# Reworked tail: leftover feature rows for the fourth block, reordered block epilogues, and a two-step closing with the last bank split in half

A Trainium2 kernel in raw Bass, reviewed for correctness before it was run.

## The reference

~~~python
import numpy as np
import jax
import jax.numpy as jnp
def _softmax(x, axis=-1):
    return jax.nn.softmax(x, axis=axis)
def _gelu(x):
    return jax.nn.gelu(x, approximate=True)
def _silu(x):
    return jax.nn.silu(x)
def _sigmoid(x):
    return jax.nn.sigmoid(x)
def _layernorm(x, axis=-1, eps=1e-05):
    m = jnp.mean(x, axis=axis, keepdims=True)
    v = jnp.var(x, axis=axis, keepdims=True)
    return (x - m) / jnp.sqrt(v + eps)
def _scatter_add(tgt, idx, src, axis=0):
    return tgt.at[idx].add(src)
def _segment_sum(src, seg, n):
    return jax.ops.segment_sum(src, seg, n)
kernel_name = 'mk_rec_standalone_d1_rec_r8_2b2dd8'
def setup_inputs(seed: int=0):
    np.random.seed(seed)
    _w = jnp.asarray
    def _rec_inputs():
        import jax
        import jax.numpy as jnp
        _rk = jax.random.key(seed)
        r_features = jax.random.uniform(jax.random.fold_in(_rk, 1), (1024, 2, 5128), jnp.float32, 0.0, 1)
        r_stm = 0.00782532 + 1.00527 * jax.random.normal(jax.random.fold_in(_rk, 2), (1024, 2, 1), jnp.float32)
        return (r_features, r_stm)
    r_features, r_stm = _rec_inputs()
    def _L0_rec_setup():
        import jax, jax.numpy as jnp
        import numpy as np
        B, P, NUM_FEATURES, M = (512, 2, 5128, 512)
        key = jax.random.key(seed)
        ks = jax.random.split(key, 8)
        return {'features': jax.random.uniform(ks[0], (B, P, NUM_FEATURES), dtype=jnp.float32), 'stm': jax.random.normal(ks[1], (B, P, 1), dtype=jnp.float32), 'W_ft': jax.random.normal(ks[2], (M, NUM_FEATURES), dtype=jnp.float32) * 0.01, 'b_ft': jax.random.normal(ks[3], (M,), dtype=jnp.float32) * 0.01, 'W1': jax.random.normal(ks[4], (32, 2 * M), dtype=jnp.float32) * 0.05, 'b1': jax.random.normal(ks[5], (32,), dtype=jnp.float32) * 0.05, 'W2': jax.random.normal(ks[6], (1, 32), dtype=jnp.float32) * 0.1, 'b2': jax.random.normal(ks[7], (1,), dtype=jnp.float32) * 0.1}
    _L0_rec_all = _L0_rec_setup()
    _L0_rec_in = {k: v for k, v in _L0_rec_all.items() if k in ('W_ft', 'b_ft', 'W1', 'b1', 'W2', 'b2')}
    del _L0_rec_all
    return {'r_features': r_features, 'r_stm': r_stm, 'L0_rec_W_ft': _L0_rec_in['W_ft'], 'L0_rec_b_ft': _L0_rec_in['b_ft'], 'L0_rec_W1': _L0_rec_in['W1'], 'L0_rec_b1': _L0_rec_in['b1'], 'L0_rec_W2': _L0_rec_in['W2'], 'L0_rec_b2': _L0_rec_in['b2']}
def reference(r_features, r_stm, L0_rec_W_ft, L0_rec_b_ft, L0_rec_W1, L0_rec_b1, L0_rec_W2, L0_rec_b2):
    import jax
    import jax.numpy as jnp
    def _L0_rec_ref(features, stm, W_ft, b_ft, W1, b1, W2, b2):
        import jax, jax.numpy as jnp
        import numpy as np
        B, P, NUM_FEATURES, M = (512, 2, 5128, 512)
        w = jnp.einsum('bpf,mf->bpm', features, W_ft) + b_ft
        accumulator = stm * w
        l1_x = jnp.clip(accumulator, 0.0, 1.0).reshape(features.shape[0], -1)
        l2_x = jnp.clip(l1_x @ W1.T + b1, 0.0, 1.0)
        return l2_x @ W2.T + b2
    y = _L0_rec_ref(r_features, r_stm, L0_rec_W_ft, L0_rec_b_ft, L0_rec_W1, L0_rec_b1, L0_rec_W2, L0_rec_b2)
    return y
_drawn_inputs = setup_inputs
def setup_inputs(seed=0):
    import zlib
    import numpy as np
    out = dict(_drawn_inputs(seed))
    spreads = {}
    factors = {'L0_rec_b_ft': 2.797}
    for name, (base, spread) in spreads.items():
        noise = np.random.default_rng([zlib.crc32(name.encode()), seed]).standard_normal(out[name].shape)
        drawn = base * np.exp(spread * noise) if base else spread * noise
        out[name] = jnp.asarray(drawn.astype(out[name].dtype))
    for name, factor in factors.items():
        out[name] = (out[name] * factor).astype(out[name].dtype)
    return out
~~~

## The kernel before

This version passed the check below.

~~~python
from contextlib import ExitStack
import concourse.bass as bass
from concourse import mybir
F32 = mybir.dt.float32
F32R = mybir.dt.float32r
ALU = mybir.AluOpType
ACT = mybir.ActivationFunctionType
P = 128
BANK = 512
WARM_UP = 22
K_PAIRS = 20
COLS = 1024
MH = 256
PASSES = 3
STEPS = PASSES * K_PAIRS + K_PAIRS // 2
STAGED = 4
OPEN = 12
RAW = 6
RAW_HOME = 4
HI = 3
OPEN_HALVES = ((0, 0), (1, 0), (2, 0), (0, 1), (3, 0), (1, 1), (2, 1), (3, 1)) + tuple(
    (g, pos) for g in range(STAGED, OPEN) for pos in range(2))
TURN = 2 * K_PAIRS
LATE_S2 = STAGED
HALVES = (((0, 0, 0), (1, 1, 4)), ((1, 1, 0), (0, 0, 4)), ((1, 0, 0), (0, 1, 4)), ((0, 0, 0), (1, 1, 0)))
def pass_of(g):
    f = min(g // K_PAIRS, PASSES)
    return f, g - f * K_PAIRS
def feature_net(nc, x_p, w_p, x_rest, w_rest, stm, b_ft, w1_t, b1, w2_t, b2, out):
    L1 = w1_t.shape[2]
    Q = P // L1
    QB = BANK // Q
    M = 2 * MH
    UT = M // P
    PERSP = COLS // BANK
    KT1 = PERSP * UT
    R = 8
    ctx = ExitStack()
    with ctx:
        base = (nc.sbuf_base + 63) // 64 * 64
        place = [base]
        def sb(name, shape, dt=F32, at=None):
            nbytes = 4
            for n in shape[1:]:
                nbytes *= n
            offset = place[0] if at is None else at
            if at is None:
                place[0] += (nbytes + 63) // 64 * 64
            return nc.alloc_sbuf_tensor_at(name, shape, dt, offset=offset)
        def sem(name):
            return ctx.enter_context(nc.semaphore(name))
        CST = 2 * RAW_HOME
        TST = CST + 4
        KEPT = 2 * RAW
        OUT = TST + 8
        xs_at = place[0]
        xs = sb("xs", [P, TST + K_PAIRS, COLS])
        x_lo = [sb("x_lo_home", [P, CST, COLS], F32R, at=xs_at),
                sb("x_lo_early", [P, 4, COLS], F32R, at=xs_at + 4 * CST * COLS),
                sb("x_lo_late", [P, 4, COLS], F32R, at=xs_at + 4 * TST * COLS)]
        ws_at = place[0]
        ws = sb("ws", [P, KEPT + K_PAIRS, MH])
        w_lo = sb("w_lo", [P, RAW, 2, MH], F32R, at=ws_at)
        x_hi = sb("x_hi", [P, HI, 2, COLS], F32R)
        w_hi = sb("w_hi", [P, HI, 2, MH], F32R)
        c_at = place[0]
        c_early = sb("c_early", [P, 2, 2 * COLS])
        c_late = sb("c_late", [P, 2, 2 * COLS], at=xs_at + 4 * CST * COLS)
        c_all = [c_early[:, 0, :], c_early[:, 1, :], c_late[:, 0, :], c_late[:, 1, :]]
        open_x = sb("open_x", [P, STAGED, COLS], at=c_at)
        xr_raw = sb("xr_raw", [P, 2, COLS], at=c_at)
        wr_raw = sb("wr_raw", [P, 3, MH], at=c_at + 8 * COLS)
        xr_low = sb("xr_low", [P, 2, COLS], F32R, at=c_at)
        wr_low = sb("wr_low", [P, 3, MH], F32R, at=c_at + 8 * COLS)
        xr_at = place[0]
        xr = sb("xr", [P, 2, COLS], F32R)
        open_w = sb("open_w", [P, STAGED, MH], at=xr_at)
        wr = sb("wr", [P, 3, MH], F32R)
        stm_at = xs_at + 4 * (TST + 4) * COLS
        stm_all = sb("stm_all", [P, 2, COLS], at=stm_at)
        part = sb("part", [P, 2, BANK], at=stm_at + 8 * COLS)
        hid = sb("hid", [P, 2, QB], at=stm_at + 12 * COLS)
        res = sb("res", [Q, 2, QB], at=stm_at + 13 * COLS)
        b_ft_col = sb("b_ft_col", [P, UT])
        w1_sb = sb("w1_sb", [P, KT1, L1])
        b1_col = sb("b1_col", [P, 1])
        add_up = sb("add_up", [P, L1])
        w2_diag = sb("w2_diag", [P, Q])
        b2_col = sb("b2_col", [Q, 1])
        idle = sb("idle", [P, BANK // 2], mybir.dt.bfloat16)
        sums = ctx.enter_context(nc.psum_tensor("sums", [P, 8, BANK], F32))
        x_loaded = [sem(f"x_loaded{j}") for j in range(RAW)]
        w_loaded = [sem(f"w_loaded{j}") for j in range(RAW)]
        t_loaded = [sem(f"t_loaded{j}") for j in range(RAW)]
        s_loaded = [sem(f"s_loaded{j}") for j in range(RAW)]
        open_w_loaded = [sem(f"open_w_loaded{j}") for j in range(STAGED)]
        open_x_loaded = [sem(f"open_x_loaded{j}") for j in range(STAGED + 1)]
        open_hi = sem("open_hi")
        open_lo = sem("open_lo")
        a_done = sem("a_done")
        x_sum = sem("x_sum")
        w_sum = sem("w_sum")
        s_kept = sem("s_kept")
        x_hi_ready = sem("x_hi_ready")
        w_hi_ready = sem("w_hi_ready")
        x_lo_ready = sem("x_lo_ready")
        w_lo_ready = sem("w_lo_ready")
        step_done = sem("step_done")
        bank_full = sem("bank_full")
        drained = sem("drained")
        seeded = sem("seeded")
        idle_zeroed = sem("idle_zeroed")
        rest_loaded = sem("rest_loaded")
        rest_hi = sem("rest_hi")
        rest_signed = sem("rest_signed")
        rest_low = sem("rest_low")
        rest_ready = sem("rest_ready")
        const_zeroed = sem("const_zeroed")
        add_up_built = sem("add_up_built")
        b_loaded = sem("b_loaded")
        head_loaded = sem("head_loaded")
        stm_loaded = sem("stm_loaded")
        c_sum = sem("c_sum")
        act_ready = sem("act_ready")
        last_sum = sem("last_sum")
        l1_full = sem("l1_full")
        part_ready = sem("part_ready")
        l1_summed = sem("l1_summed")
        hid_ready = sem("hid_ready")
        l2_full = sem("l2_full")
        res_ready = sem("res_ready")
        stored = sem("stored")
        REST_DMAS = P // (2 * R) + Q
        HEAD_DMAS = 2 + 2 * Q
        def slot(g):
            return g % RAW if g < TURN else (g - TURN) % RAW
        def raw_x(g):
            n = slot(g)
            if n < RAW_HOME:
                return 2 * n
            return (CST if g < TURN else TST) + 2 * (n - RAW_HOME)
        def raw_w(g):
            return 2 * slot(g)
        def x_pair(g):
            f, k = pass_of(g)
            i = raw_x(g)
            j = TST + k if f < 2 else i + 1
            return xs[:, i:j + 1:j - i, :]
        def low_x(g):
            n = slot(g)
            if n < RAW_HOME:
                return x_lo[0][:, 2 * n:2 * n + 2, :]
            n = 2 * (n - RAW_HOME)
            return x_lo[1 if g < TURN else 2][:, n:n + 2, :]
        def w_pair(g):
            f, k = pass_of(g)
            i = raw_w(g)
            j = KEPT + k if f == 1 else i + 1
            return ws[:, i:j + 1:j - i, :]
        def loads_x(g):
            f, _ = pass_of(g)
            return 0 if g < STAGED else 2 if f == PASSES else 1
        def loads_w(g):
            f, _ = pass_of(g)
            return 2 if f == PASSES else 1
        def x_count(g):
            return 16 * sum(loads_x(i) for i in range(g + 1) if slot(i) == slot(g))
        def w_count(g):
            return 16 * sum(loads_w(i) for i in range(g + 1) if slot(i) == slot(g))
        def t_count(k):
            return 16 * (k // RAW + 1)
        def later(g):
            return g - OPEN + 1
        def pieces(g, pos):
            if (g, pos) == (0, 0) or (g < STAGED and pos == 1):
                return (0, BANK), (BANK, COLS)
            return ((0, COLS),)
        def halves_before(n):
            return sum(1 + len(pieces(*half)) for half in OPEN_HALVES[:n])
        def x_sums(g):
            return g + 1 + min(g + 1, STAGED)
        def kept_count(g):
            f, k = pass_of(g)
            if f == 0:
                return max(g + 1 - LATE_S2, 0)
            return K_PAIRS - LATE_S2 + k + 1 if f == 1 and k < LATE_S2 else K_PAIRS
        block = ctx.enter_context(nc.Block())
        @block.sync
        def _(sp):
            sp.dma_start(open_x[:, 0, 0:BANK], x_p[0, :, 0, 0:BANK]).then_inc(open_x_loaded[0], 16)
            sp.dma_start(open_x[:, 0, BANK:COLS], x_p[0, :, 0, BANK:COLS]).then_inc(open_x_loaded[STAGED], 16)
            for g, pos in OPEN_HALVES[1:2 * STAGED]:
                if pos == 0:
                    if g > 1:
                        sp.dma_start(open_w[:, g, :], w_p[g, :, 0, :]).then_inc(open_w_loaded[g], 16)
                    sp.dma_start(open_x[:, g, :], x_p[g, :, 0, :]).then_inc(open_x_loaded[g], 16)
                else:
                    sp.dma_start(ws[:, raw_w(g) + 1, :], w_p[g, :, 1, :]).then_inc(w_loaded[g], 16)
                    sp.dma_start(ws[:, KEPT + g, :], w_p[g, :, 2, :]).then_inc(s_loaded[g], 16)
                    sp.dma_start(xs[:, TST + g, :], x_p[g, :, 1, :]).then_inc(t_loaded[g], 16)
            for g in range(STAGED, STEPS):
                f, k = pass_of(g)
                if g in (TURN + RAW_HOME, TURN + RAW_HOME + 1):
                    sp.wait_ge(x_sum, x_sums(TURN + 2 * (g - TURN - RAW_HOME) + 1))
                elif TURN <= g < TURN + RAW_HOME:
                    sp.wait_ge(step_done, g - RAW_HOME + 1)
                elif g >= RAW:
                    sp.wait_ge(step_done, g - RAW + 1)
                i, j, n = raw_w(g), raw_x(g), slot(g)
                if f == 0:
                    sp.dma_start(ws[:, i:i + 2, :], w_p[k, :, 0:2, :]).then_inc(w_loaded[n], 16)
                    sp.dma_start(ws[:, KEPT + k, :], w_p[k, :, 2, :]).then_inc(s_loaded[n], 16)
                    sp.dma_start(xs[:, j, :], x_p[k, :, 0, :]).then_inc(x_loaded[n], 16)
                    sp.dma_start(xs[:, TST + k, :], x_p[k, :, 1, :]).then_inc(t_loaded[n], 16)
                elif f == 1:
                    sp.dma_start(ws[:, i:i + 2, :], w_p[k, :, 0:2, :]).then_inc(w_loaded[n], 16)
                    sp.dma_start(xs[:, j:j + 2, :], x_p[k, :, 1:3, :]).then_inc(x_loaded[n], 16)
                elif f == 2:
                    sp.dma_start(ws[:, i:i + 2, :], w_p[k, :, 2:4, :]).then_inc(w_loaded[n], 16)
                    sp.dma_start(xs[:, j:j + 2, :], x_p[k, :, 2:4, :]).then_inc(x_loaded[n], 16)
                else:
                    for pos in range(2):
                        sp.dma_start(ws[:, i + pos, :], w_p[2 * k + pos, :, 3, :]).then_inc(w_loaded[n], 16)
                        sp.dma_start(xs[:, j + pos, :], x_p[2 * k + pos, :, 3, :]).then_inc(x_loaded[n], 16)
                if g == TURN + 10:
                    sp.wait_ge(x_sum, x_sums(TURN + 5))
                    sp.dma_start(stm_all[:, :, :].rearrange("p h n -> p (h n)"),
                                 stm.rearrange("(a n) -> a n", a=1).broadcast_to([P, 2 * COLS]))\
                        .then_inc(stm_loaded, 16)
            for n, h in enumerate((1, 0)):
                sp.wait_ge(res_ready, n + 1)
                sp.dma_start(out.rearrange("(h q n) -> h q n", h=2, q=Q)[h], res[:, h, :]).then_inc(stored, 16)
            sp.wait_ge(stored, 32)
        @block.gpsimd
        def _(pool):
            pool.memset(add_up[:, :], 0.0).then_inc(add_up_built, 1)
            pool.memset(b1_col[:, :], 0.0).then_inc(const_zeroed, 1)
            pool.memset(w2_diag[:, :], 0.0).then_inc(const_zeroed, 1)
            for g in range(P // L1):
                pool.wait_ge(add_up_built, g + 1)
                pool.affine_select(out=add_up[:, :], in_=add_up[:, :], compare_op=ALU.not_equal, fill=1.0,
                                   base=-L1 * g, pattern=[[-1, L1]], channel_multiplier=1)\
                    .then_inc(add_up_built, 1)
            pool.wait_ge(step_done, 9)
            pool.dma_start(b_ft_col[:, :], b_ft).then_inc(b_loaded, 16)
            pool.dma_start(xr_raw[:, :, :], x_rest).then_inc(rest_loaded, 16)
            pool.dma_start(wr_raw[:, 0:2, :], w_rest).then_inc(rest_loaded, 16)
            pool.dma_start(w1_sb[:, :, :], w1_t).then_inc(head_loaded, 16)
            pool.wait_ge(const_zeroed, 2)
            pool.dma_start(b1_col[0:L1, :], b1).then_inc(head_loaded, 16)
            for q in range(Q):
                pool.dma_start(w2_diag[q * L1:(q + 1) * L1, q:q + 1], w2_t).then_inc(head_loaded, 16)
                pool.dma_start(b2_col[q:q + 1, :], b2).then_inc(head_loaded, 16)
            pool.wait_ge(rest_low, 1)
            for q in range(2 * R, P, 4 * R):
                pool.dma_start(wr[q:q + 2 * R, :, :].bitcast(F32), wr_low[q:q + 2 * R, :, :].bitcast(F32))\
                    .then_inc(rest_ready, 16)
            pool.wait_ge(rest_low, 2)
            for q in range(R, P, 2 * R):
                pool.dma_start(xr[q:q + R, :, :].bitcast(F32), xr_low[q:q + R, :, :].bitcast(F32))\
                    .then_inc(rest_ready, 16)
        @block.scalar
        def _(sc):
            def open_half(n, g, pos):
                if g >= HI:
                    sc.wait_ge(step_done if pos else a_done, g - HI + 1)
                if pos == 0 and g < STAGED:
                    sc.wait_ge(open_w_loaded[g], 16)
                    nc.scalar.activation(w_hi[:, g % HI, 0, :], open_w[:, g, :], ACT.Copy).then_inc(open_hi, 1)
                    sc.wait_ge(open_x_loaded[g], 16)
                    for i, (a, b) in enumerate(pieces(g, 0)):
                        if i:
                            sc.wait_ge(open_x_loaded[STAGED], 16)
                        nc.scalar.activation(x_hi[:, g % HI, 0, a:b], open_x[:, g, a:b], ACT.Copy).then_inc(open_hi, 1)
                elif pos == 0:
                    sc.wait_ge(w_loaded[slot(g)], w_count(g))
                    nc.scalar.activation(w_hi[:, g % HI, 0, :], ws[:, raw_w(g), :], ACT.Copy).then_inc(open_hi, 1)
                    sc.wait_ge(x_loaded[slot(g)], x_count(g))
                    nc.scalar.activation(x_hi[:, g % HI, 0, :], xs[:, raw_x(g), :], ACT.Copy).then_inc(open_hi, 1)
                else:
                    sc.wait_ge(w_sum, g + 1)
                    nc.scalar.activation(w_hi[:, g % HI, 1, :], ws[:, raw_w(g) + 1, :], ACT.Copy)\
                        .then_inc(open_hi, 1)
                    parts = pieces(g, 1)
                    for i, (a, b) in enumerate(parts):
                        sc.wait_ge(x_sum, x_sums(g) - len(parts) + i + 1)
                        nc.scalar.activation(x_hi[:, g % HI, 1, a:b], xs[:, TST + g, a:b], ACT.Copy)\
                            .then_inc(open_hi, 1)
            def round_step(g):
                f, k = pass_of(g)
                sc.wait_ge(step_done, g - HI + 1)
                if f < PASSES:
                    sc.wait_ge(w_sum, g + 1)
                    if f == 1 and k < LATE_S2:
                        sc.wait_ge(s_kept, kept_count(g))
                else:
                    sc.wait_ge(w_loaded[slot(g)], w_count(g))
                nc.scalar.activation(w_hi[:, g % HI, :, :], w_pair(g), ACT.Copy).then_inc(w_hi_ready, 1)
                if f < PASSES:
                    sc.wait_ge(x_sum, x_sums(g))
                else:
                    sc.wait_ge(x_loaded[slot(g)], x_count(g))
                nc.scalar.activation(x_hi[:, g % HI, :, :], x_pair(g), ACT.Copy).then_inc(x_hi_ready, 1)
            def seed(b):
                sc.wait_ge(drained, 16 + b + 1)
                nc.scalar.activation(sums[:, b, :], c_all[0][:, b * BANK:(b + 1) * BANK], ACT.Identity,
                                     bias=b_ft_col[:, b // 2:b // 2 + 1]).then_inc(seeded, 1)
            def drain(f, banks=range(8)):
                for b in banks:
                    if b < 7:
                        sc.wait_ge(bank_full, 7 * f + b + 1)
                    else:
                        sc.wait_ge(step_done, K_PAIRS * (f + 1))
                    half, n = divmod(b, 4)
                    src = sums[:, b, :]
                    cols = slice(n * BANK, (n + 1) * BANK)
                    if f == 0:
                        nc.scalar.activation(c_all[half][:, cols], src, ACT.Copy).then_inc(drained, 1)
                    elif f == 1:
                        bias = b_ft_col[:, 2 + n // 2:3 + n // 2]
                        if half == 0:
                            nc.scalar.activation(c_all[2][:, cols], src, ACT.Copy).then_inc(drained, 1)
                        else:
                            nc.scalar.activation(c_all[3][:, cols], src, ACT.Identity, bias=bias)\
                                .then_inc(drained, 1)
                    else:
                        m = 2 * half + n // 2
                        to = xs[:, OUT + 2 * half + n // 2, (n % 2) * BANK:(n % 2 + 1) * BANK]
                        nc.scalar.activation(to, src, ACT.Identity, bias=b_ft_col[:, m:m + 1])\
                            .then_inc(drained, 1)
                        if 2 <= b <= 3:
                            seed(b - 2)
                        if b == 3:
                            seed(2)
                            seed(3)
            for g in range(2):
                sc.dma_start(open_w[:, g, :], w_p[g, :, 0, :]).then_inc(open_w_loaded[g], 16)
            for n, (g, pos) in enumerate(OPEN_HALVES):
                open_half(n, g, pos)
            for g in range(OPEN, STEPS):
                if g == 14:
                    sc.wait_ge(rest_signed, 1)
                    nc.scalar.activation(wr[:, :, :], wr_raw[:, :, :], ACT.Copy).then_inc(rest_hi, 1)
                if g == 15:
                    sc.wait_ge(rest_loaded, 16 * 2)
                    nc.scalar.activation(xr[:, :, :], xr_raw[:, :, :], ACT.Copy).then_inc(rest_hi, 1)
                if g == K_PAIRS + 2:
                    sc.wait_ge(rest_ready, 16 * REST_DMAS)
                    drain(0)
                if g == TURN + 2:
                    sc.wait_ge(b_loaded, 16)
                    drain(1)
                if g == 3 * K_PAIRS + 1:
                    drain(2, range(4))
                if g == 3 * K_PAIRS + 2:
                    drain(2, range(4, 8))
                round_step(g)
            sc.wait_ge(head_loaded, 16 * HEAD_DMAS)
            for n, h in enumerate((1, 0)):
                sc.wait_ge(l1_full, n + 1)
                nc.scalar.activation(part[:, h, :], sums[:, 4 + n, :], ACT.Identity,
                                     bias=b1_col[:, 0:1]).then_inc(part_ready, 1)
        @block.vector
        def _(dve):
            def open_low(n, g, pos):
                before = halves_before(n)
                if pos == 0 and g < STAGED:
                    w_src, x_src = open_w[:, g, :], open_x[:, g, :]
                elif pos == 0:
                    w_src, x_src = ws[:, raw_w(g), :], xs[:, raw_x(g), :]
                else:
                    w_src, x_src = ws[:, raw_w(g) + 1, :], xs[:, TST + g, :]
                dve.wait_ge(open_hi, before + 1)
                nc.vector.tensor_tensor(w_lo[:, slot(g), pos, :], w_src, w_hi[:, g % HI, pos, :].bitcast(F32),
                                        ALU.subtract).then_inc(open_lo, 1)
                for i, (a, b) in enumerate(pieces(g, pos)):
                    dve.wait_ge(open_hi, before + 2 + i)
                    nc.vector.tensor_tensor(low_x(g)[:, pos, a:b], x_src[:, a:b],
                                            x_hi[:, g % HI, pos, a:b].bitcast(F32), ALU.subtract)\
                        .then_inc(open_lo, 1)
            def sums_of(g):
                f, k = pass_of(g)
                i, j, n = raw_w(g), raw_x(g), slot(g)
                staged = g < STAGED
                dve.wait_ge(w_loaded[n], w_count(g))
                if f == 0:
                    if staged:
                        dve.wait_ge(open_w_loaded[g], 16)
                    dve.wait_ge(s_loaded[n], t_count(k))
                    nc.vector.tensor_tensor(ws[:, i + 1, :], ws[:, i + 1, :], ws[:, KEPT + k, :], ALU.add)\
                        .then_inc(w_sum, 1)
                    dve.wait_ge(t_loaded[n], t_count(k))
                    if staged:
                        dve.wait_ge(open_x_loaded[g], 16)
                        if g == 0:
                            dve.wait_ge(open_x_loaded[STAGED], 16)
                    else:
                        dve.wait_ge(x_loaded[n], x_count(g))
                    b11 = open_x[:, g, :] if staged else xs[:, j, :]
                    for a, b in pieces(g, 1):
                        nc.vector.tensor_tensor(xs[:, TST + k, a:b], xs[:, TST + k, a:b], b11[:, a:b],
                                                ALU.subtract).then_inc(x_sum, 1)
                    if k >= LATE_S2:
                        dve.wait_ge(w_sum, g + 1)
                        nc.vector.tensor_tensor(ws[:, KEPT + k, :], ws[:, i + 1, :], ws[:, i, :], ALU.subtract)\
                            .then_inc(s_kept, 1)
                elif f == 1:
                    nc.vector.tensor_tensor(ws[:, i, :], ws[:, i, :], ws[:, i + 1, :], ALU.subtract)\
                        .then_inc(w_sum, 1)
                    if k < LATE_S2:
                        dve.wait_ge(w_sum, g + 1)
                        nc.vector.tensor_tensor(ws[:, KEPT + k, :], ws[:, KEPT + k, :], ws[:, i, :], ALU.subtract)\
                            .then_inc(s_kept, 1)
                    dve.wait_ge(x_loaded[n], x_count(g))
                    nc.vector.tensor_tensor(x_pair(g), xs[:, j + 1:j + 2, :].broadcast_to([P, 2, COLS]),
                                            x_pair(g), ALU.subtract).then_inc(x_sum, 1)
                elif f == 2:
                    dve.wait_ge(s_kept, K_PAIRS)
                    nc.vector.tensor_tensor(ws[:, i + 1, :], ws[:, i + 1, :], ws[:, KEPT + k, :], ALU.subtract)\
                        .then_inc(w_sum, 1)
                    dve.wait_ge(x_loaded[n], x_count(g))
                    nc.vector.tensor_tensor(xs[:, j + 1, :], xs[:, j + 1, :], xs[:, TST + k, :], ALU.subtract)\
                        .then_inc(x_sum, 1)
            def low_step(g):
                dve.wait_ge(s_kept, kept_count(g))
                dve.wait_ge(w_hi_ready, later(g))
                nc.vector.tensor_tensor(w_lo[:, slot(g), :, :], w_pair(g),
                                        w_hi[:, g % HI, :, :].bitcast(F32), ALU.subtract).then_inc(w_lo_ready, 1)
                dve.wait_ge(x_hi_ready, later(g))
                nc.vector.tensor_tensor(low_x(g), x_pair(g),
                                        x_hi[:, g % HI, :, :].bitcast(F32), ALU.subtract).then_inc(x_lo_ready, 1)
            def combine(block_, m, other, after):
                cols = slice(m * COLS, (m + 1) * COLS)
                dve.wait_ge(drained, after)
                nc.vector.tensor_tensor(c_all[block_][:, cols], c_all[block_][:, cols], other, ALU.add)\
                    .then_inc(c_sum, 1)
            def scale(block_, h, m, summed):
                cols = slice(m * COLS, (m + 1) * COLS)
                dve.wait_ge(stm_loaded, 16)
                dve.wait_ge(c_sum, summed)
                nc.vector.tensor_tensor(c_all[block_][:, cols], c_all[block_][:, cols],
                                        stm_all[:, h, :], ALU.mult).then_inc(c_sum, 1)
            def clip(block_, summed):
                dve.wait_ge(c_sum, summed)
                nc.vector.tensor_scalar(c_all[block_][:, :], c_all[block_][:, :], 0.0, 1.0, ALU.max, ALU.min)\
                    .then_inc(act_ready, 1)
            def hidden(n, h):
                dve.wait_ge(l1_summed, n + 1)
                nc.vector.tensor_scalar(hid[:, h, :], sums[:, 6 + n, 0:QB], 0.0, 1.0,
                                        ALU.max, ALU.min).then_inc(hid_ready, 1)
            def result(n, h):
                dve.wait_ge(head_loaded, 16 * HEAD_DMAS)
                dve.wait_ge(l2_full, n + 1)
                nc.vector.tensor_scalar(res[:, h, :], sums[0:Q, 4 + n, 0:QB],
                                        b2_col[:, 0:1], None, ALU.add).then_inc(res_ready, 1)
            nc.vector.memset(idle[:, :], 0.0).then_inc(idle_zeroed, 1)
            for n, (g, pos) in enumerate(OPEN_HALVES):
                if pos if g < STAGED else not pos:
                    sums_of(g)
                open_low(n, g, pos)
            sums_of(OPEN)
            fourth = PASSES * K_PAIRS
            for g in range(OPEN, STEPS):
                if g + 1 < STEPS:
                    sums_of(g + 1)
                if g == 13:
                    dve.wait_ge(rest_loaded, 16 * 2)
                    nc.vector.tensor_scalar(wr_raw[:, 2, :], wr_raw[:, 1, :], -1.0, None, ALU.mult)\
                        .then_inc(rest_signed, 1)
                low_step(g)
                if g == 14:
                    dve.wait_ge(rest_hi, 1)
                    nc.vector.tensor_tensor(wr_low[:, :, :], wr_raw[:, :, :], wr[:, :, :].bitcast(F32),
                                            ALU.subtract).then_inc(rest_low, 1)
                if g == 15:
                    dve.wait_ge(rest_hi, 2)
                    nc.vector.tensor_tensor(xr_low[:, :, :], xr_raw[:, :, :], xr[:, :, :].bitcast(F32),
                                            ALU.subtract).then_inc(rest_low, 1)
                for m in range(2):
                    cols = slice(m * COLS, (m + 1) * COLS)
                    if g == TURN + 5 + m:
                        combine(3, m, c_all[2][:, cols], 16)
                    if g == TURN + 8 + m:
                        dve.wait_ge(c_sum, m + 1)
                        combine(3, m, c_all[1][:, cols], 16)
                    if g == TURN + 14 + m:
                        scale(3, 1, m, m + 3)
                if g == TURN + 17:
                    clip(3, 6)
                if g == fourth + 2:
                    for m in range(2):
                        combine(1, m, xs[:, OUT + m, :], 24)
                if g == fourth + 3:
                    for m in range(2):
                        scale(1, 1, m, m + 7)
                    clip(1, 10)
                if g == fourth + 4:
                    for m in range(2):
                        combine(2, m, xs[:, OUT + 2 + m, :], 24)
                if g == fourth + 5:
                    for m in range(2):
                        scale(2, 0, m, m + 11)
                    clip(2, 14)
            for b in range(4):
                cols = slice(b * BANK, (b + 1) * BANK)
                dve.wait_ge(bank_full, 7 * PASSES + b + 1)
                nc.vector.scalar_tensor_tensor(out=c_all[0][:, cols], in0=sums[:, b, :], scalar=1.0,
                                               in1=stm_all[:, 0, (b % 2) * BANK:(b % 2 + 1) * BANK],
                                               op0=ALU.mult, op1=ALU.mult).then_inc(last_sum, 1)
                dve.wait_ge(last_sum, b + 1)
                nc.vector.tensor_scalar(c_all[0][:, cols], c_all[0][:, cols], 0.0, 1.0, ALU.max, ALU.min)\
                    .then_inc(act_ready, 1)
            hidden(0, 1)
            hidden(1, 0)
            result(0, 1)
            result(1, 0)
        @block.tensor
        def _(pe):
            def product(bank, w, x, m, c, start, stop=False):
                return nc.tensor.matmul(sums[:, bank, :], w[:, m * P:(m + 1) * P], x[:, c * BANK:(c + 1) * BANK],
                                        start=start, stop=stop, skip_group_check=True)
            def operands(g, wpos, xpos):
                return (w_hi[:, g % HI, wpos, :], w_lo[:, slot(g), wpos, :],
                        x_hi[:, g % HI, xpos, :], low_x(g)[:, xpos, :])
            def open_products(n, g, pos):
                before = halves_before(n)
                _, _, bank = HALVES[0][pos]
                wh, wl, xh, xl = operands(g, pos, pos)
                split = len(pieces(g, pos)) > 1
                groups = ((0,), (1,)) if split else ((0, 1),)
                for i, cs in enumerate(groups):
                    pe.wait_ge(open_hi, before + 2 + i)
                    for c in cs:
                        for m in range(2):
                            product(bank + m * 2 + c, wh, xh, m, c, g == 0)
                    pe.wait_ge(open_lo, before + 1)
                    for m in range(2):
                        for c in cs:
                            product(bank + m * 2 + c, wl, xh, m, c, False)
                    pe.wait_ge(open_lo, before + 2 + i)
                    for c in cs:
                        for m in range(2):
                            mm = product(bank + m * 2 + c, wh, xl, m, c, False)
                mm.then_inc(step_done if pos else a_done, 1)
            def step(g):
                f, k = pass_of(g)
                last = g == STEPS - 1 or (f < PASSES and k == K_PAIRS - 1)
                for n, (wpos, xpos, bank) in enumerate(HALVES[f]):
                    wh, wl, xh, xl = operands(g, wpos, xpos)
                    first = k == 0 and (n == 0 or f < PASSES)
                    start = first and (f == 0 or (f == 1 and bank == 4))
                    if n == 0:
                        pe.wait_ge(w_hi_ready, later(g))
                        pe.wait_ge(x_hi_ready, later(g))
                        if last:
                            pe.wait_ge(w_lo_ready, later(g))
                            pe.wait_ge(x_lo_ready, later(g))
                    for m in range(2):
                        for c in range(PERSP):
                            b = bank + m * 2 + c
                            if first:
                                if f < PASSES:
                                    pe.wait_ge(drained, 8 * (f - 1) + b + 1)
                                else:
                                    pe.wait_ge(seeded, b + 1)
                            product(b, wh, xh, m, c, start)
                            if last and f < PASSES:
                                product(b, wh, xl, m, c, False)
                                mm = product(b, wl, xh, m, c, False, stop=True)
                                if not (n == 1 and m == 1 and c == PERSP - 1):
                                    mm.then_inc(bank_full, 1)
                        if last and f < PASSES:
                            continue
                        if n == 0 and m == 0 and not last:
                            pe.wait_ge(w_lo_ready, later(g))
                            pe.wait_ge(x_lo_ready, later(g))
                        for c in range(PERSP):
                            product(bank + m * 2 + c, wh, xl, m, c, False)
                        for c in range(PERSP):
                            mm = product(bank + m * 2 + c, wl, xh, m, c, False)
                mm.then_inc(step_done, 1)
            def closing():
                g = STEPS - 1
                pe.wait_ge(w_lo_ready, later(g))
                pe.wait_ge(x_lo_ready, later(g))
                for m in range(2):
                    for c in range(PERSP):
                        b = m * 2 + c
                        for pos in range(2):
                            wh, wl, xh, xl = operands(g, pos, pos)
                            product(b, wh, xh, m, c, False)
                            product(b, wh, xl, m, c, False)
                            mm = product(b, wl, xh, m, c, False, stop=pos == 1)
                        mm.then_inc(bank_full, 1)
                add_halves(0, 1, True)
                add_halves(1, 0, False)
                for b in range(3):
                    first_layer_of_bank(b)
                first_layer_of_bank(3).then_inc(l1_summed, 1)
                second_layer(0, 1)
                second_layer(1, 0)
            def rest_rows(bank, w_block, h):
                for m in range(2):
                    for c in range(PERSP):
                        q = 32 * (m * 2 + c)
                        nc.tensor.matmul(sums[:, bank + m * 2 + c, :], wr[q:q + 32, w_block, m * P:(m + 1) * P],
                                         xr[q:q + 32, h, c * BANK:(c + 1) * BANK], start=False, stop=False,
                                         skip_group_check=True)
            def first_layer(n, h, block_, mg, start, stop):
                for m in range(2):
                    for c in range(PERSP):
                        q = (c * 2 + m) * L1
                        mm = nc.tensor.matmul(sums[q:q + L1, 4 + n, :], w1_sb[:, c * UT + 2 * mg + m, :],
                                              c_all[block_][:, (m * 2 + c) * BANK:(m * 2 + c + 1) * BANK],
                                              start=start, stop=stop)
                return mm
            def first_layer_of_bank(b):
                m, c = divmod(b, PERSP)
                pe.wait_ge(act_ready, 3 + b + 1)
                for q in range(Q):
                    mm = nc.tensor.matmul(sums[q * L1:(q + 1) * L1, 7, 0:QB], w1_sb[:, c * UT + m, :],
                                          c_all[0][:, b * BANK + q * QB:b * BANK + (q + 1) * QB],
                                          start=False, stop=b == 3, skip_group_check=True)
                return mm
            def add_halves(n, h, whole):
                pe.wait_ge(part_ready, n + 1)
                for q in range(Q):
                    mm = nc.tensor.matmul(sums[q * L1:(q + 1) * L1, 6 + n, 0:QB], add_up[:, :],
                                          part[:, h, q * QB:(q + 1) * QB], start=True, stop=whole,
                                          skip_group_check=True)
                if whole:
                    mm.then_inc(l1_summed, 1)
            def second_layer(n, h):
                pe.wait_ge(hid_ready, n + 1)
                nc.tensor.matmul(sums[0:Q, 4 + n, 0:QB], w2_diag[:, :], hid[:, h, :],
                                 start=True, stop=True).then_inc(l2_full, 1)
            pe.wait_ge(idle_zeroed, 1)
            for _ in range(WARM_UP):
                nc.tensor.matmul(sums[:, 7, 0:BANK // 2], idle[:, 0:P], idle[:, :], start=True, stop=True)
            for n, (g, pos) in enumerate(OPEN_HALVES):
                open_products(n, g, pos)
            for g in range(OPEN, STEPS - 1):
                step(g)
                if g == K_PAIRS + 9:
                    pe.wait_ge(rest_ready, 16 * REST_DMAS)
                    rest_rows(4, 1, 1)
                if g == TURN + 9:
                    rest_rows(0, 0, 1)
                    rest_rows(4, 1, 0)
                    rest_rows(4, 2, 1)
            pe.wait_ge(head_loaded, 16 * HEAD_DMAS)
            pe.wait_ge(add_up_built, 1 + Q)
            pe.wait_ge(drained, 24)
            pe.wait_ge(act_ready, 2)
            first_layer(0, 1, 1, 0, True, False)
            first_layer(0, 1, 3, 1, False, True).then_inc(l1_full, 1)
            pe.wait_ge(act_ready, 3)
            first_layer(1, 0, 2, 1, True, True).then_inc(l1_full, 1)
            rest_rows(0, 0, 0)
            closing()
def kernel(**inputs):
    import numpy as np
    import concourse.bacc as bacc
    from concourse.bass_utils import run_bass_kernel_spmd
    arr = {k: np.asarray(v) for k, v in inputs.items()}
    x = arr["r_features"]
    w = arr["L0_rec_W_ft"]
    B, PERSP, F = x.shape
    half = B // 2
    full = 2 * K_PAIRS * P
    x_t = x.reshape(2, half, PERSP, F).transpose(3, 0, 2, 1).reshape(F, 2, PERSP * half)
    x_k = x_t[:full].reshape(K_PAIRS, 2, P, 2, COLS)
    x_p = np.stack([x_k[:, 0, :, 0], x_k[:, 0, :, 1], x_k[:, 1, :, 1], x_k[:, 1, :, 0]], axis=2)
    w_k = w.T[:full].reshape(K_PAIRS, 2, P, 2, MH)
    w_p = np.stack([w_k[:, 0, :, 0], w_k[:, 0, :, 1], w_k[:, 1, :, 1], w_k[:, 1, :, 0]], axis=2)
    rest = F - full
    x_rest = np.ascontiguousarray(np.tile(x_t[full:], (P // rest, 1, 1)))
    w_rest = np.ascontiguousarray(np.tile(w.T[full:].reshape(rest, 2, MH), (P // rest, 1, 1)))
    laid_out = {
        "x_p": np.ascontiguousarray(x_p),
        "w_p": np.ascontiguousarray(w_p),
        "x_rest": x_rest,
        "w_rest": w_rest,
        "stm": np.ascontiguousarray(
            arr["r_stm"].reshape(2, half, PERSP).transpose(0, 2, 1)).reshape(-1),
        "b_ft": np.ascontiguousarray(arr["L0_rec_b_ft"].reshape(-1, 128).T),
        "w1_t": np.ascontiguousarray(arr["L0_rec_W1"].T.reshape(-1, 128, 32).transpose(1, 0, 2)),
        "b1": arr["L0_rec_b1"].reshape(-1, 1),
        "w2_t": np.ascontiguousarray(arr["L0_rec_W2"].T),
        "b2": arr["L0_rec_b2"].reshape(1, 1),
    }
    nc = bacc.Bacc("TRN2", target_bir_lowering=False, num_devices=1, dynamic_dma_scratch_size=4096)
    args = [nc.dram_tensor(k, a.shape, mybir.dt.from_np(a.dtype), kind="ExternalInput").ap()
            for k, a in laid_out.items()]
    out = nc.dram_tensor("out", (B,), F32, kind="ExternalOutput").ap()
    feature_net(nc, *args, out)
    r = run_bass_kernel_spmd(nc, [laid_out], core_ids=[0])
    return r.results[0]["out"].reshape(B, 1)
~~~

## The change

The change drops the negated copy of the leftover weight rows. The nearly finished fourth block is seeded back into PSUM banks 4 to 7, its leftover rows are added there once, and it is scaled straight from PSUM. The last two steps are done bank by bank. The second half of bank 3 moves to bank 4, so the vector engine can finish one half while the tensor engine works on the other. Block epilogues are spread over more steps, and near the turn the low parts are computed before the next step's sums.

~~~diff
--- before.py
+++ after.py
@@ -6,8 +6,9 @@
 ALU = mybir.AluOpType
 ACT = mybir.ActivationFunctionType
 P = 128
 BANK = 512
+HALF = 256
 WARM_UP = 22
 K_PAIRS = 20
 COLS = 1024
 MH = 256
@@ -21,8 +22,9 @@
 OPEN_HALVES = ((0, 0), (1, 0), (2, 0), (0, 1), (3, 0), (1, 1), (2, 1), (3, 1)) + tuple(
     (g, pos) for g in range(STAGED, OPEN) for pos in range(2))
 TURN = 2 * K_PAIRS
 LATE_S2 = STAGED
+CLOSING = ((0, 0, 0, BANK), (1, 1, 0, BANK), (2, 2, 0, BANK), (3, 3, 0, HALF), (3, 4, HALF, BANK))
 HALVES = (((0, 0, 0), (1, 1, 4)), ((1, 1, 0), (0, 0, 4)), ((1, 0, 0), (0, 1, 4)), ((0, 0, 0), (1, 1, 0)))
 def pass_of(g):
     f = min(g // K_PAIRS, PASSES)
     return f, g - f * K_PAIRS
@@ -68,15 +70,15 @@
         c_late = sb("c_late", [P, 2, 2 * COLS], at=xs_at + 4 * CST * COLS)
         c_all = [c_early[:, 0, :], c_early[:, 1, :], c_late[:, 0, :], c_late[:, 1, :]]
         open_x = sb("open_x", [P, STAGED, COLS], at=c_at)
         xr_raw = sb("xr_raw", [P, 2, COLS], at=c_at)
-        wr_raw = sb("wr_raw", [P, 3, MH], at=c_at + 8 * COLS)
+        wr_raw = sb("wr_raw", [P, 2, MH], at=c_at + 8 * COLS)
         xr_low = sb("xr_low", [P, 2, COLS], F32R, at=c_at)
-        wr_low = sb("wr_low", [P, 3, MH], F32R, at=c_at + 8 * COLS)
+        wr_low = sb("wr_low", [P, 2, MH], F32R, at=c_at + 8 * COLS)
         xr_at = place[0]
         xr = sb("xr", [P, 2, COLS], F32R)
         open_w = sb("open_w", [P, STAGED, MH], at=xr_at)
-        wr = sb("wr", [P, 3, MH], F32R)
+        wr = sb("wr", [P, 2, MH], F32R)
         stm_at = xs_at + 4 * (TST + 4) * COLS
         stm_all = sb("stm_all", [P, 2, COLS], at=stm_at)
         part = sb("part", [P, 2, BANK], at=stm_at + 8 * COLS)
         hid = sb("hid", [P, 2, QB], at=stm_at + 12 * COLS)
@@ -108,14 +110,15 @@
         step_done = sem("step_done")
         bank_full = sem("bank_full")
         drained = sem("drained")
         seeded = sem("seeded")
+        half_moved = sem("half_moved")
         idle_zeroed = sem("idle_zeroed")
         rest_loaded = sem("rest_loaded")
         rest_hi = sem("rest_hi")
-        rest_signed = sem("rest_signed")
         rest_low = sem("rest_low")
         rest_ready = sem("rest_ready")
+        rest_full = sem("rest_full")
         const_zeroed = sem("const_zeroed")
         add_up_built = sem("add_up_built")
         b_loaded = sem("b_loaded")
         head_loaded = sem("head_loaded")
@@ -243,9 +246,9 @@
                     .then_inc(add_up_built, 1)
             pool.wait_ge(step_done, 9)
             pool.dma_start(b_ft_col[:, :], b_ft).then_inc(b_loaded, 16)
             pool.dma_start(xr_raw[:, :, :], x_rest).then_inc(rest_loaded, 16)
-            pool.dma_start(wr_raw[:, 0:2, :], w_rest).then_inc(rest_loaded, 16)
+            pool.dma_start(wr_raw[:, :, :], w_rest).then_inc(rest_loaded, 16)
             pool.dma_start(w1_sb[:, :, :], w1_t).then_inc(head_loaded, 16)
             pool.wait_ge(const_zeroed, 2)
             pool.dma_start(b1_col[0:L1, :], b1).then_inc(head_loaded, 16)
             for q in range(Q):
@@ -304,8 +307,13 @@
             def seed(b):
                 sc.wait_ge(drained, 16 + b + 1)
                 nc.scalar.activation(sums[:, b, :], c_all[0][:, b * BANK:(b + 1) * BANK], ACT.Identity,
                                      bias=b_ft_col[:, b // 2:b // 2 + 1]).then_inc(seeded, 1)
+            def seed_again(b):
+                sc.wait_ge(c_sum, 4)
+                sc.wait_ge(drained, 16 + b + 1)
+                nc.scalar.activation(sums[:, b, :], c_all[3][:, (b - 4) * BANK:(b - 3) * BANK], ACT.Copy)\
+                    .then_inc(seeded, 1)
             def drain(f, banks=range(8)):
                 for b in banks:
                     if b < 7:
                         sc.wait_ge(bank_full, 7 * f + b + 1)
@@ -338,12 +346,11 @@
             for n, (g, pos) in enumerate(OPEN_HALVES):
                 open_half(n, g, pos)
             for g in range(OPEN, STEPS):
                 if g == 14:
-                    sc.wait_ge(rest_signed, 1)
+                    sc.wait_ge(rest_loaded, 16 * 2)
                     nc.scalar.activation(wr[:, :, :], wr_raw[:, :, :], ACT.Copy).then_inc(rest_hi, 1)
                 if g == 15:
-                    sc.wait_ge(rest_loaded, 16 * 2)
                     nc.scalar.activation(xr[:, :, :], xr_raw[:, :, :], ACT.Copy).then_inc(rest_hi, 1)
                 if g == K_PAIRS + 2:
                     sc.wait_ge(rest_ready, 16 * REST_DMAS)
                     drain(0)
@@ -353,14 +360,20 @@
                 if g == 3 * K_PAIRS + 1:
                     drain(2, range(4))
                 if g == 3 * K_PAIRS + 2:
                     drain(2, range(4, 8))
+                if g == 3 * K_PAIRS + 5:
+                    for b in range(4, 8):
+                        seed_again(b)
                 round_step(g)
             sc.wait_ge(head_loaded, 16 * HEAD_DMAS)
             for n, h in enumerate((1, 0)):
                 sc.wait_ge(l1_full, n + 1)
                 nc.scalar.activation(part[:, h, :], sums[:, 4 + n, :], ACT.Identity,
                                      bias=b1_col[:, 0:1]).then_inc(part_ready, 1)
+            sc.wait_ge(step_done, STEPS - 2)
+            sc.wait_ge(part_ready, 1)
+            nc.scalar.activation(sums[:, 4, HALF:BANK], sums[:, 3, HALF:BANK], ACT.Copy).then_inc(half_moved, 1)
         @block.vector
         def _(dve):
             def open_low(n, g, pos):
                 before = halves_before(n)
@@ -433,14 +446,14 @@
                 cols = slice(m * COLS, (m + 1) * COLS)
                 dve.wait_ge(drained, after)
                 nc.vector.tensor_tensor(c_all[block_][:, cols], c_all[block_][:, cols], other, ALU.add)\
                     .then_inc(c_sum, 1)
-            def scale(block_, h, m, summed):
+            def scale(block_, h, m, src, summed):
                 cols = slice(m * COLS, (m + 1) * COLS)
                 dve.wait_ge(stm_loaded, 16)
                 dve.wait_ge(c_sum, summed)
-                nc.vector.tensor_tensor(c_all[block_][:, cols], c_all[block_][:, cols],
-                                        stm_all[:, h, :], ALU.mult).then_inc(c_sum, 1)
+                nc.vector.tensor_tensor(c_all[block_][:, cols], src, stm_all[:, h, :], ALU.mult)\
+                    .then_inc(c_sum, 1)
             def clip(block_, summed):
                 dve.wait_ge(c_sum, summed)
                 nc.vector.tensor_scalar(c_all[block_][:, :], c_all[block_][:, :], 0.0, 1.0, ALU.max, ALU.min)\
                     .then_inc(act_ready, 1)
@@ -460,15 +473,15 @@
                 open_low(n, g, pos)
             sums_of(OPEN)
             fourth = PASSES * K_PAIRS
             for g in range(OPEN, STEPS):
+                low_first = TURN - 1 <= g < TURN + 3
+                if low_first:
+                    low_step(g)
                 if g + 1 < STEPS:
                     sums_of(g + 1)
-                if g == 13:
-                    dve.wait_ge(rest_loaded, 16 * 2)
-                    nc.vector.tensor_scalar(wr_raw[:, 2, :], wr_raw[:, 1, :], -1.0, None, ALU.mult)\
-                        .then_inc(rest_signed, 1)
-                low_step(g)
+                if not low_first:
+                    low_step(g)
                 if g == 14:
                     dve.wait_ge(rest_hi, 1)
                     nc.vector.tensor_tensor(wr_low[:, :, :], wr_raw[:, :, :], wr[:, :, :].bitcast(F32),
                                             ALU.subtract).then_inc(rest_low, 1)
@@ -482,33 +495,32 @@
                         combine(3, m, c_all[2][:, cols], 16)
                     if g == TURN + 8 + m:
                         dve.wait_ge(c_sum, m + 1)
                         combine(3, m, c_all[1][:, cols], 16)
-                    if g == TURN + 14 + m:
-                        scale(3, 1, m, m + 3)
-                if g == TURN + 17:
-                    clip(3, 6)
+                    if g == fourth:
+                        combine(1, m, xs[:, OUT + m, :], 20)
+                    if g == fourth + 1:
+                        scale(1, 1, m, c_all[1][:, cols], m + 5)
+                    if g == fourth + 3:
+                        combine(2, m, xs[:, OUT + 2 + m, :], 24)
+                    if g == fourth + 4:
+                        scale(2, 0, m, c_all[2][:, cols], m + 9)
                 if g == fourth + 2:
+                    clip(1, 8)
+                if g == fourth + 5:
+                    clip(2, 12)
+                    dve.wait_ge(rest_full, 1)
                     for m in range(2):
-                        combine(1, m, xs[:, OUT + m, :], 24)
-                if g == fourth + 3:
-                    for m in range(2):
-                        scale(1, 1, m, m + 7)
-                    clip(1, 10)
-                if g == fourth + 4:
-                    for m in range(2):
-                        combine(2, m, xs[:, OUT + 2 + m, :], 24)
-                if g == fourth + 5:
-                    for m in range(2):
-                        scale(2, 0, m, m + 11)
-                    clip(2, 14)
-            for b in range(4):
-                cols = slice(b * BANK, (b + 1) * BANK)
-                dve.wait_ge(bank_full, 7 * PASSES + b + 1)
-                nc.vector.scalar_tensor_tensor(out=c_all[0][:, cols], in0=sums[:, b, :], scalar=1.0,
-                                               in1=stm_all[:, 0, (b % 2) * BANK:(b % 2 + 1) * BANK],
+                        scale(3, 1, m, sums[:, 4 + 2 * m:6 + 2 * m, :].rearrange("p b n -> p (b n)"), 12)
+                if g == fourth + 6:
+                    clip(3, 14)
+            for n, (b, src, lo, hi) in enumerate(CLOSING):
+                cols = slice(b * BANK + lo, b * BANK + hi)
+                dve.wait_ge(bank_full, 7 * PASSES + n + 1)
+                nc.vector.scalar_tensor_tensor(out=c_all[0][:, cols], in0=sums[:, src, lo:hi], scalar=1.0,
+                                               in1=stm_all[:, 0, (b % 2) * BANK + lo:(b % 2) * BANK + hi],
                                                op0=ALU.mult, op1=ALU.mult).then_inc(last_sum, 1)
-                dve.wait_ge(last_sum, b + 1)
+                dve.wait_ge(last_sum, n + 1)
                 nc.vector.tensor_scalar(c_all[0][:, cols], c_all[0][:, cols], 0.0, 1.0, ALU.max, ALU.min)\
                     .then_inc(act_ready, 1)
             hidden(0, 1)
             hidden(1, 0)
@@ -579,46 +591,49 @@
                         for c in range(PERSP):
                             mm = product(bank + m * 2 + c, wl, xh, m, c, False)
                 mm.then_inc(step_done, 1)
             def closing():
-                g = STEPS - 1
-                pe.wait_ge(w_lo_ready, later(g))
-                pe.wait_ge(x_lo_ready, later(g))
-                for m in range(2):
-                    for c in range(PERSP):
-                        b = m * 2 + c
+                pe.wait_ge(w_lo_ready, later(STEPS - 1))
+                pe.wait_ge(x_lo_ready, later(STEPS - 1))
+                for n, (b, dst, lo, hi) in enumerate(CLOSING):
+                    m, c = divmod(b, PERSP)
+                    if b == 3:
+                        pe.wait_ge(half_moved, 1)
+                    for g in (STEPS - 2, STEPS - 1):
                         for pos in range(2):
                             wh, wl, xh, xl = operands(g, pos, pos)
-                            product(b, wh, xh, m, c, False)
-                            product(b, wh, xl, m, c, False)
-                            mm = product(b, wl, xh, m, c, False, stop=pos == 1)
-                        mm.then_inc(bank_full, 1)
-                add_halves(0, 1, True)
+                            for w, x in ((wh, xh), (wh, xl), (wl, xh)):
+                                mm = nc.tensor.matmul(sums[:, dst, lo:hi], w[:, m * P:(m + 1) * P],
+                                                      x[:, c * BANK + lo:c * BANK + hi], start=False,
+                                                      stop=g == STEPS - 1 and pos == 1, skip_group_check=True)
+                    mm.then_inc(bank_full, 1)
                 add_halves(1, 0, False)
-                for b in range(3):
-                    first_layer_of_bank(b)
-                first_layer_of_bank(3).then_inc(l1_summed, 1)
+                for n, (b, _, lo, hi) in enumerate(CLOSING):
+                    mm = first_layer_of_bank(n, b, lo // QB, hi // QB)
+                mm.then_inc(l1_summed, 1)
                 second_layer(0, 1)
                 second_layer(1, 0)
             def rest_rows(bank, w_block, h):
                 for m in range(2):
                     for c in range(PERSP):
                         q = 32 * (m * 2 + c)
-                        nc.tensor.matmul(sums[:, bank + m * 2 + c, :], wr[q:q + 32, w_block, m * P:(m + 1) * P],
-                                         xr[q:q + 32, h, c * BANK:(c + 1) * BANK], start=False, stop=False,
-                                         skip_group_check=True)
+                        mm = nc.tensor.matmul(sums[:, bank + m * 2 + c, :],
+                                              wr[q:q + 32, w_block, m * P:(m + 1) * P],
+                                              xr[q:q + 32, h, c * BANK:(c + 1) * BANK], start=False, stop=False,
+                                              skip_group_check=True)
+                return mm
             def first_layer(n, h, block_, mg, start, stop):
                 for m in range(2):
                     for c in range(PERSP):
                         q = (c * 2 + m) * L1
                         mm = nc.tensor.matmul(sums[q:q + L1, 4 + n, :], w1_sb[:, c * UT + 2 * mg + m, :],
                                               c_all[block_][:, (m * 2 + c) * BANK:(m * 2 + c + 1) * BANK],
                                               start=start, stop=stop)
                 return mm
-            def first_layer_of_bank(b):
+            def first_layer_of_bank(n, b, q_from, q_to):
                 m, c = divmod(b, PERSP)
-                pe.wait_ge(act_ready, 3 + b + 1)
-                for q in range(Q):
+                pe.wait_ge(act_ready, 3 + n + 1)
+                for q in range(q_from, q_to):
                     mm = nc.tensor.matmul(sums[q * L1:(q + 1) * L1, 7, 0:QB], w1_sb[:, c * UT + m, :],
                                           c_all[0][:, b * BANK + q * QB:b * BANK + (q + 1) * QB],
                                           start=False, stop=b == 3, skip_group_check=True)
                 return mm
@@ -638,26 +653,25 @@
             for _ in range(WARM_UP):
                 nc.tensor.matmul(sums[:, 7, 0:BANK // 2], idle[:, 0:P], idle[:, :], start=True, stop=True)
             for n, (g, pos) in enumerate(OPEN_HALVES):
                 open_products(n, g, pos)
-            for g in range(OPEN, STEPS - 1):
+            for g in range(OPEN, STEPS - 2):
                 step(g)
-                if g == K_PAIRS + 9:
+                if g == TURN + 9:
                     pe.wait_ge(rest_ready, 16 * REST_DMAS)
-                    rest_rows(4, 1, 1)
-                if g == TURN + 9:
                     rest_rows(0, 0, 1)
                     rest_rows(4, 1, 0)
-                    rest_rows(4, 2, 1)
+                if g == PASSES * K_PAIRS + 3:
+                    pe.wait_ge(seeded, 8)
+                    rest_rows(4, 1, 1).then_inc(rest_full, 1)
+                    rest_rows(0, 0, 0)
             pe.wait_ge(head_loaded, 16 * HEAD_DMAS)
             pe.wait_ge(add_up_built, 1 + Q)
-            pe.wait_ge(drained, 24)
-            pe.wait_ge(act_ready, 2)
+            pe.wait_ge(act_ready, 3)
             first_layer(0, 1, 1, 0, True, False)
             first_layer(0, 1, 3, 1, False, True).then_inc(l1_full, 1)
-            pe.wait_ge(act_ready, 3)
             first_layer(1, 0, 2, 1, True, True).then_inc(l1_full, 1)
-            rest_rows(0, 0, 0)
+            add_halves(0, 1, True)
             closing()
 def kernel(**inputs):
     import numpy as np
     import concourse.bacc as bacc
~~~

## The check

The check is the build for the chip, then a run in the instruction-level simulator with its race detector on. The run must end, and the outputs must be finite and agree with the reference within bounds. The ways it can end:

A. it passes
B. a data race: two accesses to the same memory (SBUF, PSUM or DRAM) that nothing orders, a PSUM bank conflict among them
C. a semaphore race: a wait that different increments can meet, or an increment or clear that is not ordered with a wait and can change what the wait sees
D. deadlock or hang: instructions wait on each other for ever, whether the build finds the cycle, the simulator stops, or the run times out
E. NaN or inf turns up in an output or on the way
F. wrong values: finite, but they differ from the reference by more than the check allows
G. a read of memory that was never written or still holds another tile's data, or an access out of bounds
H. the build refuses the kernel: no space, an operand or instruction that the hardware rules do not allow, or a check of the builder such as low-precision accumulation
I. the chip stops the program with an error

## The review, before the run

**Leftover algebra.** Banks 4–7 carry pass 1 into pass 2. The old code added `rest_rows(4, 1, 1)` in pass 1 and cancelled it with block 2 of `wr`. Both calls are gone. Block 2 still gets `(4, 1, 0)`, block 1 gets `(0, 0, 1)` and block 0 gets `(0, 0, 0)`. Block 3 gets its term after reseeding. No `w_block` above 1 remains, so the `[P, 2, MH]` tiles suffice.

**Reseeding banks 4–7.** ACT waits for `c_sum` 4, the fourth combine into `c_all[3]`, and for its own drains at 21 to 24. PE then touches only banks 0–3 until `pe.wait_ge(seeded, 8)`, and 4 + 4 seeds make 8. DVE waits for `rest_full`, which also orders its write of `c_all[3]` after ACT's read.
- The written bits of these banks have been set since pass 1's start, so `start=False` adds to the seed. This matches the PSUM page of the Trainium skill: engine writes leave the bits alone. The older `seed` relies on the same rule.
- `scale` reads two adjacent banks as 1024 columns. It has one PSUM input, and columns `m*2+c` match `c_all[3]`.

**Counts.**
- `c_sum`: block 3 combines give 1–4, block 1 combines 5–6, scales 7–8, block 2 combines 9–10, scales 11–12, block 3 scales 13–14. The waits 5/6, 8, 9/10, 12 and 14 fit.
- `act_ready`: three clips, then five closing pieces, 4–8. `3 + n + 1` fits.
- `bank_full`: 21 before closing, then 22–26.
- `step_done` now ends at 68. ACT's `STEPS - 2` is 68, and `round_step(69)` needs 67.
- `drained` 20 covers exactly the rows `OUT` and `OUT + 1` that the earlier `combine(1, …)` reads.

**Deadlock.** After step 63 PE waits for seeds that ACT issues before `round_step(65)`. ACT gets there with `step_done` 62, so no cycle forms. DVE waits for `rest_full` only after `low_step(65)`, and PE needs only step 63 for it. PE waits for `act_ready` 3 after step 67, whose low parts DVE makes after `clip(3, 14)`. Rounding steps 68 and 69 needs only steps 65 and 66.

**`low_first` at g = 39–42.** `low_step(g)` needs `sums_of(g)`, which ran one trip earlier. `sums_of(40)` to `sums_of(43)` need loads gated by `step_done` 37 to 40, all reachable. SP's waits for loads 44 and 45 are met by `sums_of(41)` and `sums_of(43)`.

**Bank 3 to bank 4.** The move waits for step 67 and, after ACT's own read of bank 4, for `part_ready`. PE waits for `half_moved` before touching bank 3 again or bank 4's upper half.
- Both `first_layer(0, …)` calls write all 512 columns in all four quadrants, so bank 4's bits are set and accumulation continues.
- `second_layer(0, 1)` restarts bank 4 only after `hid_ready`, which DVE raises after its last read there.
- Removing `pe.wait_ge(drained, 24)` is covered by `seeded` 8 and `act_ready` 3.

**Closing operands.** Steps 68 and 69 use high slots 2 and 0 and low slots 4 and 5, with no later writer. The last two pieces take quarters 0–1 and 2–3, so each hidden column group is summed once.

**Leftover staging.** ACT waits for both loads at g = 14. DVE inherits that through `rest_hi`. The twelve `rest_ready` DMAs are unchanged and are waited for before the first use at step 49.

**Least trusted.** DVE reads banks 4–7, and ACT reads half of bank 3, after matmuls issued with `stop=False`. Then `first_layer` starts on banks 4 and 5 without `skip_group_check`. The PSUM page allows a synchronised read in mid-group. The banks' last started groups were already closed with `stop`, and the later matmuls have `start=False` and skip the check. A stricter builder or simulator check remains the residual risk.

Chances: A 0.89, B 0.03, C 0.01, D 0.02, E 0.005, F 0.02, G 0.005, H 0.015, I 0.005.
Forecast: A

## The result

The version passed the check. It also gave the right result on a Trainium2 chip.

## Which parts matter

Each of these was run through the same check:

- the change without its part at lines 583 to 659 (from `g = STEPS - 1`) of the kernel before: was refused by the build ("IndexError: index 2 for dimension 1 is out of range [0, 2) for [128, 2, 256]. Note bass does not support negative indexing. /   line 708, in kernel: feature_net(nc, *args, out) /   line 529, in feature_net: @block.tensor")

## Why

The version passed the check and also gave the right result on a Trainium2 chip. The one run with a part left out, the change without its part at lines 583 to 659, was refused by the build: "IndexError: index 2 for dimension 1 is out of range [0, 2) for [128, 2, 256]". The smaller `wr` has the shape [128, 2, 256], and the old tensor code still called `rest_rows(4, 2, 1)`. Shrinking `wr` and dropping that call therefore belong together. That run stops at a shape and says nothing about the new ordering. What follows is read from the code.

**Leftover rows.** The old pair was a term added in pass 1 and cancelled in pass 2. Both are gone, so banks 4 to 7 carry no fourth-block leftover into the third block. The term is added once, after the reseed, by `rest_rows(4, 1, 1).then_inc(rest_full, 1)`. Keeping the pass 1 call without its cancelling partner would have counted it twice in block 3 and once wrongly in block 2 (not run).

**Reseeding banks 4 to 7.** `sc.wait_ge(c_sum, 4)` makes the seed the finished sum of `c_all[3]`, and `sc.wait_ge(drained, 16 + b + 1)` keeps it after the drain of the same bank. `pe.wait_ge(seeded, 8)` holds the tensor engine until four early and four late seeds are written. `dve.wait_ge(rest_full, 1)` then orders both the PSUM read and the overwrite of `c_all[3]`. A wait for 4 seeds would already be met by the first four, leaving the matmuls free to reach banks 4 to 7 too early (not run).

**The moved half bank.** ACT's read of bank 4 for `part` precedes its write there through `sc.wait_ge(part_ready, 1)`. The tensor engine waits with `pe.wait_ge(half_moved, 1)` before either half of bank 3.

Accumulating onto ACT's data needs written bits that are set. The first layer wrote all 512 columns of bank 4 in four quadrants. Bank 6 would not have served: `add_halves(0, 1, True)` starts a group there on only 128 columns, and per the PSUM page of the Trainium skill a start clears the bits of the whole bank. The closing matmuls would have overwritten the moved partial sum (not run).

The move also gives the last two pieces separate banks. With both in bank 3, the vector engine's read of the first half and the matmuls of the second would share a bank with nothing between them (not run).

**Counts.** There are 12 opening increments of `step_done` and 56 from steps 12 to 67, which meets `STEPS - 2`, or 68. `bank_full` stands at 21 before closing and ends at 26. `c_sum` ends at 14. `act_ready` goes from 3 to 8, matching `3 + n + 1`.

**No cycle.** In code order, the tensor engine waits for seed 8 after step 63, and ACT issues those seeds after `round_step(64)`, which needs `step_done` 62. The vector engine waits for `rest_full` after `low_step(65)`. The holder, the tensor engine, needs only step 63 and the seeds.

The evidence does not settle which waits are indispensable. `sc.wait_ge(step_done, STEPS - 2)` looks doubled, since `l1_full` is raised after step 67 in the tensor engine's own order.

## On a chip

The check covers the written bits under the reseeded banks and the moved half, and PSUM bank conflicts, through the simulator's model and its race detector. The PSUM skill page says the hardware does not arbitrate a collision. The chip run shown gave the right result, which agrees with the model on both. How many runs or timings that covers is not shown.

## The review in hindsight

The forecast was A, and it was right. The deciding steps were the seed count ("4 + 4 seeds make 8"), the `step_done` total of 68 against `STEPS - 2`, and the check that "Both `first_layer(0, …)` calls write all 512 columns in all four quadrants". That last point makes the moved half accumulate instead of being overwritten.

"No `w_block` above 1 remains" is the point that the run with the tensor part left out confirms: the old call with block 2 fails on the smaller `wr`.

The least-trusted place was a builder or simulator check on PSUM reads after matmuls with `stop=False`, and on `first_layer` restarting banks 4 and 5. The builder and the simulator accepted both.

One thin spot is the bank choice. The review shows that bank 4 works and that its later restart is safe. It does not say that another bank, such as 6, would have lost its bits, nor that the split would conflict without the move.

## What to carry to other kernels

When partial sums are written back to PSUM by ScalarE and matmuls then add to them, find the last group start on each quadrant of that bank and check that it, or matmuls after it, wrote the same columns there. The PSUM page says a start clears the whole bank's bits on the quadrants it writes, and engine writes do not set them. When a tile loses a block, search every engine's code for the old index: here the unchanged tensor code alone made the build refuse the kernel. When a shared counter gains increments, recount each wait from the first trip.
